# A change to a kernel

A Trainium2 kernel in raw Bass for eight cores. Each change is traced through the code before it is run; then its result is given, and at the end why.

## The inputs

From the reference program:

~~~python
kernel_name = 'mk_seq_postln_d1_jaxref_1024_0634b2'
def setup_inputs(seed: int = 0):
    np.random.seed(seed)
    _w = jnp.asarray
    def _L0_attn_setup():
        import jax, jax.numpy as jnp
        import numpy as np
        B, S, E, H, D = (2, 2048, 1024, 16, 64)
        key = jax.random.key(seed)
        ks = jax.random.split(key, 9)
        sc = 0.02
        return {'x': jax.random.normal(ks[0], (B, S, E), dtype=jnp.float32), 'Wq': jax.random.normal(ks[1], (H, E, D), dtype=jnp.float32) * sc, 'bq': jax.random.normal(ks[2], (H, D), dtype=jnp.float32) * sc, 'Wk': jax.random.normal(ks[3], (H, E, D), dtype=jnp.float32) * sc, 'bk': jax.random.normal(ks[4], (H, D), dtype=jnp.float32) * sc, 'Wv': jax.random.normal(ks[5], (H, E, D), dtype=jnp.float32) * sc, 'bv': jax.random.normal(ks[6], (H, D), dtype=jnp.float32) * sc, 'Wo': jax.random.normal(ks[7], (E, E), dtype=jnp.float32) * sc, 'bo': jax.random.normal(ks[8], (E,), dtype=jnp.float32) * sc}
    _L0_attn_in = _L0_attn_setup()
    def _L0_ffn_setup():
        import jax, jax.numpy as jnp
        import numpy as np
        DIM = 1024
        HIDDEN = 3072
        SCALE = 1.0 / 127.0
        def _dequant(w_int, dtype):
            return w_int.astype(dtype) * jnp.asarray(SCALE, dtype)
        key = jax.random.key(seed)
        k_x, k_g, k_u, k_d = jax.random.split(key, 4)
        x = jax.random.normal(k_x, (4, 2048, DIM), dtype=jnp.float32)
        w_gate = jax.random.randint(k_g, (HIDDEN, DIM), -127, 128, dtype=jnp.int32)
        w_up = jax.random.randint(k_u, (HIDDEN, DIM), -127, 128, dtype=jnp.int32)
        w_down = jax.random.randint(k_d, (DIM, HIDDEN), -127, 128, dtype=jnp.int32)
        return {'x': x, 'w_gate': w_gate, 'w_up': w_up, 'w_down': w_down}
    _L0_ffn_in = _L0_ffn_setup()
    _d = {
        "L0_attn_x": _L0_attn_in["x"],
        "L0_attn_Wq": _L0_attn_in["Wq"],
        "L0_attn_bq": _L0_attn_in["bq"],
        "L0_attn_Wk": _L0_attn_in["Wk"],
        "L0_attn_bk": _L0_attn_in["bk"],
        "L0_attn_Wv": _L0_attn_in["Wv"],
        "L0_attn_bv": _L0_attn_in["bv"],
        "L0_attn_Wo": _L0_attn_in["Wo"],
        "L0_attn_bo": _L0_attn_in["bo"],
        "L0_ffn_w_gate": _L0_ffn_in["w_gate"],
        "L0_ffn_w_up": _L0_ffn_in["w_up"],
        "L0_ffn_w_down": _L0_ffn_in["w_down"],
    }
    _x0 = _d["L0_attn_x"]
    _d["L0_attn_x"] = jax.random.normal(jax.random.fold_in(jax.random.key(seed), 1), (4, 4096, 1024), dtype=_x0.dtype)
    del _x0
    return _d
~~~

## The kernel

This version passes the check below. Parts that the changes do not touch are left out, as marked.

~~~python
import numpy as np
import ml_dtypes
from contextlib import ExitStack
import concourse.bass as bass
import concourse.mybir as mybir
from concourse.bass_utils import run_bass_kernel_spmd
F32 = mybir.dt.float32
BF16 = mybir.dt.bfloat16
I32 = mybir.dt.int32
AF = mybir.ActivationFunctionType
ALU = mybir.AluOpType
SEQ, EMB, NHEAD, DHEAD, HID = 4096, 1024, 16, 64, 3072
NPAIR, NEC, NHC = 8, 8, 24
NQ = 2048
NTC = SEQ // 128
# ... lines 16 to 58 stand in the diff
        self._attention()
        self._network()
    def _first_units(self):
        for i in range(8):
            self._unit('K', 0, i)
            self._unit('V', 0, 2 * i)
            self._unit('V', 0, 2 * i + 1)
            if i % 2:
                self._unit('Q', 0, i // 2)
            if 1 <= i <= 4:
# ... lines 69 to 150 stand in the diff
        def v(g, first, last):
            return [('V', g, i) for i in range(first, last)]
        def rows(qts):
            out = []
            for qt in qts:
                out += [('W', qt, 0), ('W', qt, 1)]
                if qt:
                    out.append(('T', qt - 1))
# ... lines 159 to 174 stand in the diff
            self.pe.append(('G', w))
# ... lines 176 to 196 stand in the diff
            if half:
                self._waves(*range(48, 96))
            for qt in range(8 * half, 8 * half + 8):
                self._unit('Y', qt, 0)
                if qt % 8:
                    self.dve.append(('N', 16 + qt - 1))
                self._unit('Y', qt, 1)
                self.act.append(('R', 16 + qt))
            self.dve.append(('N', 16 + qt))
    def _new(self, *unit):
        self.unit_no[unit] = len(self.units)
        self.units.append(unit)
# ... lines 209 to 215 stand in the diff
def build():
    nc = bass.Bass("TRN2", target_bir_lowering=False)
    es = ExitStack()
    d = {}
    for name, shape, dt in [
        ('x', (8, 128, NEC, 512), F32), ('xq', (NQ, EMB), F32),
        ('wq', (NPAIR, 128, NEC, 128), F32), ('wk', (NPAIR, 128, NEC, 128), F32),
        ('wv', (4, 128, NEC, 256), F32), ('wo', (128, NPAIR, EMB), F32),
        ('bq', (128, NPAIR), F32), ('bk', (128, NPAIR), F32),
# ... lines 225 to 232 stand in the diff
    es.enter_context(nc.sbuf_tensor('arena', [128, 207 * KB], mybir.dt.uint8))
    def place(name, kb, shape, dt):
        return nc.alloc_sbuf_tensor_at(name, list(shape), dt, offset=SBUF0 + int(kb * KB))
    o_allT = place('o_allT', 0, [128, NPAIR, NQ], BF16)
    x1T = place('x1T', 0, [128, NEC, NQ], BF16)
    xT = place('xT', 32, [128, NEC, SEQ], BF16)
    x1 = place('x1', 32, [128, 16, EMB], BF16)
# ... lines 240 to 268 stand in the diff
    st = place('st', 206.78125, [128, 2, 2, 6], F32)
    mv = place('mv', 206.875, [128, 2, 2], F32)
    ln_sb = place('ln_sb', 206.90625, [128, 2, 1], F32)
# ... lines 272 to 279 stand in the diff
        return (hc + 8) % NHC
    plan = Plan()
    ntile = len(plan.tiles)
    def sem(name):
# ... lines 284 to 290 stand in the diff
    sem_wv = [sem(f'sem_wv{i}') for i in range(2)]
    sem_wo = sem('sem_wo')
    sem_wgu = [sem(f'sem_wgu{i}') for i in range(4)]
    sem_wd = sem('sem_wd')
    sem_xq = [sem(f'sem_xq{i}') for i in range(2)]
    sem_unit = sem('sem_unit')
    sem_ev = sem('sem_ev')
    sem_s = sem('sem_s')
# ... lines 299 to 308 stand in the diff
    sem_ln = sem('sem_ln')
    sem_rs = sem('sem_rs')
    sem_n = sem('sem_n')
    sem_g = sem('sem_g')
    sem_u = sem('sem_u')
# ... lines 314 to 321 stand in the diff
            for name, dst in consts:
                sp.dma_start(dst[:], d[name]).then_inc(sem_const, 16)
            sp.wait_ge(sem_xin[7], 16)
            sp.dma_start(bo_sb[:], d['bo']).then_inc(sem_bo, 16)
            for qt in range(16):
                if qt < 2:
                    sp.wait_ge(sem_unit, plan.done('V', 3, 15))
                else:
                    sp.wait_ge(sem_ev, plan.done('W', qt - 2, 1))
                sp.dma_start(xq_sb[:, qt % 2], d['xq'][qt * 128:(qt + 1) * 128]).then_inc(
# ... lines 332 to 338 left out
        def _(pool):
            def load_qk(p):
                if p >= 2:
                    pool.wait_ge(sem_unit, plan.done('K', p - 2, 7))
                    pool.wait_ge(sem_unit, plan.done('Q', p - 2, 3))
                pool.dma_start(wk_sb[:, p % 2], d['wk'][p]).then_inc(sem_wk[p % 2], 16)
                pool.dma_start(wq_sb[:, p % 2], d['wq'][p]).then_inc(sem_wq[p % 2], 16)
            def load_v(g):
                if g >= 2:
                    pool.wait_ge(sem_unit, plan.done('V', g - 2, 15))
                pool.dma_start(wv_sb[:, g % 2], d['wv'][g]).then_inc(sem_wv[g % 2], 16)
            def load_x(b):
                pool.dma_start(xT[:, :, b * 512:(b + 1) * 512], d['x'][b]).then_inc(sem_xin[b], 16)
            def add_bias(qt):
                pool.wait_ge(sem_xq[qt % 2], 16 * (qt // 2 + 1))
                pool.tensor_add(xq_sb[:, qt % 2], xq_sb[:, qt % 2], bo_sb[:]).then_inc(sem_xqb, 1)
            def load_gu(i):
                if i >= 4:
                    pool.wait_ge(sem_u, plan.waves.index((i - 4, 1)) + 1)
# ... lines 358 to 367 stand in the diff
            pool.dma_start(wq_sb[:, 0], d['wq'][0]).then_inc(sem_wq[0], 16)
            for b in range(2, 8):
                load_x(b)
            load_qk(1)
            load_v(2)
            load_qk(2)
            load_qk(3)
# ... lines 375 to 381 stand in the diff
            add_bias(1)
            pool.wait_ge(sem_unit, plan.done('K', 7, 7))
# ... lines 384 to 399 stand in the diff
                               d['wd'][:, 4 * c:4 * c + 4]).then_inc(sem_wd, 16)
                load_gu(10 + c)
            for i in range(16, 2 * NHC):
# ... lines 403 to 442 stand in the diff
                out = ps[:].bitcast(BF16).rearrange("p (e k) -> p e k", k=128)
                for ec in range(NEC):
                    inst = pe.transpose(out[:, ec, :], x1[:, qt, ec * 128:(ec + 1) * 128], ident[:])
                return inst
            def down(unit, ps):
                _, qt, half = unit
                if qt % 8 == 0 and half == 0:
                    pe.wait_ge(sem_h, 48 * (qt // 8 + 1))
                    pe.wait_ge(sem_wd, 16 * 6)
                for hc in range(NHC):
                    inst = pe.matmul(ps[:], hT[:, hslot(hc), (qt % 8) * 128:(qt % 8 + 1) * 128],
                                     wd_sb[:, hc, half * 512:(half + 1) * 512],
# ... lines 455 to 461 stand in the diff
                if g >= 2:
                    pe.wait_ge(sem_exp, g - 1)
                for kc, c0, n in pieces:
                    for h in range(2):
                        r = slice(64 * h, 64 * h + 64)
                        inst = pe.matmul(ps_s[g % 2][:, h, c0:c0 + n],
                                         K2T[r, p % 2, kc * 128:(kc + 1) * 128],
# ... lines 469 to 511 stand in the diff
                bank, hc = ps_s[w % 2], i % NHC
                q1 = (i // NHC) * 1024 + half * 512
                if w < 2:
                    pe.wait_ge(sem_exp, ntile - 1 + w)
                if half == 0:
                    pe.wait_ge(sem_wgu[i % 4], 32 * (i // 4 + 1))
                if hc == 0:
                    pe.wait_ge(sem_ev, plan.done('T', q1 // 128 + 3))
                if w >= 2:
                    pe.wait_ge(sem_silu, w - 1)
                for ec in range(NEC):
                    inst = pe.matmul(bank[:, 0, :], wgb[:, i % 4, ec, :], x1T[:, ec, q1:q1 + 512],
                                     start=(ec == 0), stop=(ec == NEC - 1))
                inst.then_inc(sem_g, 1)
                if w >= 2:
                    pe.wait_ge(sem_h, w - 1)
                for ec in range(NEC):
                    inst = pe.matmul(bank[:, 1, :], wub[:, i % 4, ec, :], x1T[:, ec, q1:q1 + 512],
# ... lines 530 to 569 stand in the diff
                    act.activation(ln_sb[:, no % 2], mv[:, no % 2, 1:2], AF.Ln,
                                   bias=eps_sb[:]).then_inc(sem_ln, 1)
                    act.wait_ge(sem_ln, no + 1)
                    act.activation(rs[:, no % 2], ln_sb[:, no % 2], AF.Exp,
                                   scale=-0.5).then_inc(sem_rs, 1)
                else:
# ... lines 576 to 578 left out
                    act.activation(gs[:, no % 2], ps_s[no % 2][:, 0, :], AF.Silu,
                                   scale=1.0 / 127.0).then_inc(sem_silu, 1)
        @block.vector
        def _(dve):
            def project(unit, ps):
                kind, a, i = unit
                if kind == 'K':
                    dve.tensor_scalar(K2T[:, a % 2, i * 512:(i + 1) * 512], ps[:],
                                      bk_sb[:, a:a + 1], None, ALU.add).then_inc(sem_ev, 1)
                elif kind == 'Q':
# ... lines 589 to 615 stand in the diff
                    dve.wait_ge(sem_bn, 2 * norm + 2)
                    dve.bn_aggr(mv[:, norm % 2, :], st[:, norm % 2]).then_inc(sem_mv, 1)
            def rows_out(unit, ps, no):
                _, qt, half = unit
                cols = slice(half * 512, (half + 1) * 512)
                if half == 0:
                    dve.wait_ge(sem_xqb, qt + 1)
                    if qt >= 2:
                        dve.wait_ge(sem_n, qt - 1)
                dve.tensor_add(y1[:, qt % 2, cols], ps[:], xq_sb[:, qt % 2, cols]).then_inc(sem_ev, 1)
                dve.wait_ge(sem_ev, no + 1)
                statistics(y1[:, qt % 2, cols], half, qt)
            def down(unit, ps, no):
                _, qt, half = unit
                cols = slice(half * 512, (half + 1) * 512)
                if half == 0 and qt >= NY2:
                    dve.wait_ge(sem_y[qt % NY2], 16 * (qt // NY2))
                dve.scalar_tensor_tensor(y2[:, qt % NY2, cols], ps[:], FS2, x1[:, qt, cols],
                                         ALU.mult, ALU.add).then_inc(sem_ev, 1)
                dve.wait_ge(sem_ev, no + 1)
                statistics(y2[:, qt % NY2, cols], half, 16 + qt)
            dve.wait_ge(sem_const, 16 * len(consts))
            for what, no in plan.dve:
                if what == 'E':
                    unit, ps = plan.units[no], ps_u[no % 2]
                    dve.wait_ge(sem_unit, no + 1)
                    if unit[0] == 'W':
                        rows_out(unit, ps, no)
                    elif unit[0] == 'T':
                        qt = unit[1]
# ... lines 646 to 651 stand in the diff
                        project(unit, ps)
# ... lines 653 to 671 stand in the diff
                    if no < 16:
                        src, dst = y1[:, no % 2], x1[:, no]
                    else:
                        src = dst = y2[:, (no - 16) % NY2]
                    dve.tensor_scalar(dst, src, mv[:, no % 2, 0:1], rs[:, no % 2],
                                      ALU.subtract, ALU.mult).then_inc(sem_n, 1)
                else:
# ... lines 679 to 682 left out
                    if no == 48:
                        dve.wait_ge(sem_unit, plan.done('Y', 7, 1))
                    dve.tensor_mul(hT[:, hslot(i % NHC), q0:q0 + 512], ps_s[no % 2][:, 1, :],
                                   gs[:, no % 2]).then_inc(sem_h, 1)
    es.close()
    return nc
def _prep_shared(inp):
    bf = ml_dtypes.bfloat16
    Wq = np.asarray(inp['L0_attn_Wq'], np.float32)
    Wk = np.asarray(inp['L0_attn_Wk'], np.float32)
    Wv = np.asarray(inp['L0_attn_Wv'], np.float32)
    Wo = np.asarray(inp['L0_attn_Wo'], np.float32)
    bq = np.asarray(inp['L0_attn_bq'], np.float32)
    bk = np.asarray(inp['L0_attn_bk'], np.float32)
    bv = np.asarray(inp['L0_attn_bv'], np.float32)
# ... lines 698 to 701 left out
    def qk_tiles(W):
        fm = np.ascontiguousarray(np.transpose(W, (1, 0, 2)).reshape(EMB, EMB))
        out = np.empty((NPAIR, 128, NEC, 128), np.float32)
        for p in range(NPAIR):
            blk = fm[:, 128 * p:128 * (p + 1)]
            out[p] = blk.reshape(NEC, 128, 128).transpose(1, 0, 2)
        return np.ascontiguousarray(out)
    sh = {}
    sh['wq'] = qk_tiles(Wq)
    sh['wk'] = qk_tiles(Wk)
    vfm = np.transpose(Wv, (1, 0, 2)).reshape(EMB, EMB)
    v1 = vfm.reshape(NEC, 128, EMB).transpose(1, 0, 2)
    sh['wv'] = np.ascontiguousarray(
        v1.reshape(128, NEC, 4, 256).transpose(2, 0, 1, 3))
    sh['wo'] = np.ascontiguousarray(Wo.reshape(NPAIR, 128, EMB).transpose(1, 0, 2))
    sh['bq'] = np.ascontiguousarray(bq.reshape(NPAIR, 128).T)
    sh['bk'] = np.ascontiguousarray(bk.reshape(NPAIR, 128).T)
    sh['bo'] = np.ascontiguousarray(np.broadcast_to(bo.reshape(1, EMB), (128, EMB)))
    sh['bv'] = np.ascontiguousarray(np.broadcast_to(bv.reshape(1, EMB), (128, EMB)))
    sh['wg'] = np.ascontiguousarray(
        wg.reshape(NHC, 128, NEC, 128).transpose(0, 3, 2, 1))
# ... lines 723 to 733 stand in the diff
    return np.concatenate([np.arange(128 * c + 64 * r, 128 * c + 64 * r + 64) for c in range(NTC)])
def _key_order(r):
    own = np.arange(64 * r, 64 * r + 64)
# ... lines 737 to 743 stand in the diff
    sh = _prep_shared(inp)
    in_maps = []
    for c in range(8):
        s, r = c // 2, c % 2
        order = np.concatenate([128 * k + _key_order(r) for k in range(NTC)])
        m = dict(sh)
        m['x'] = np.ascontiguousarray(
            x[s][order].reshape(8, 512, NEC, 128).transpose(0, 3, 2, 1))
        m['xq'] = np.ascontiguousarray(x[s][own_rows(r)])
        m['mk'] = _mask(r)
        in_maps.append(m)
    nc = build()
    res = run_bass_kernel_spmd(nc, in_maps, core_ids=list(range(8)))
    out = np.empty((4, SEQ, EMB), np.float32)
    for c in range(8):
        out[c // 2, own_rows(c % 2)] = np.asarray(res.results[c]['y'])
    return out
~~~

## The check

Each version is built for the chip and then run in the instruction-level simulator with its race detector on. The run must end, and the outputs must be finite and agree with the reference within bounds. A version can fail by a data race, a semaphore race, a deadlock, NaN or inf, wrong values, a read of memory that it has not written, or a refusal by the build. The simulator fills memory that was never written with NaN and refuses most reads of bytes that still belong to an earlier tile.

## Change 1, to the kernel above

~~~diff
--- before.py
+++ after.py
@@ -16,43 +16,37 @@
 SCALE = 0.125
 FS2 = 1.0 / (127.0 * 127.0)
 EPS = 1e-5
-NSLOT = 12
-DIAG = 1.5
-LAG = 3
+NSLOT = 8
 NY2 = 4
 SBUF0 = 16512
 KB = 1024
 class Plan:
+    SIZE = dict(K=8, Q=8, V=8, W=8, Y=24, O=1, T=2)
     def __init__(self):
         self.tiles = []
         self.blocks = []
         self.block_tiles = []
+        self.block_of = []
         self.units = []
         self.unit_no = {}
         self.pe = []
         self.act = []
         self.dve = []
-        self.batches = []
-        self.batch_of = {}
         self.masked = {}
         for p in range(NPAIR):
             for t in range(4):
                 c = 8 * t
-                own = [[(kc, 0, 512)] for kc in range(c + 1)]
-                own += [[(c + 1, 0, 448), (c + 7, 448, 64)], [(c + 2, 0, 384), (c + 6, 384, 128)],
-                        [(c + 3, 0, 320), (c + 5, 320, 192)], [(c + 4, 0, 256)]]
+                own = [[(kc, 0, 512)] for kc in range(c + 2)]
+                own += [[(c + 2, 0, 384), (c + 6, 384, 128)], [(c + 3, 0, 384), (c + 7, 384, 128)],
+                        [(c + 4, 0, 256), (c + 5, 256, 256)]]
                 first = len(self.tiles)
                 for i, pieces in enumerate(own):
                     if i >= c:
                         self.masked[len(self.tiles)] = len(self.masked)
-                    self.tiles.append((p, t, pieces, sum(x[2] for x in pieces), i))
+                    self.tiles.append((p, t, pieces, i))
+                    self.block_of.append(len(self.blocks))
                 self.blocks.append((p, t))
                 self.block_tiles.append(range(first, len(self.tiles)))
-        for b, own in enumerate(self.block_tiles):
-            for i in range(0, len(own) - 1, 4):
-                group = list(own[i:i + 4] if i < len(own) - 5 else own[i:])
-                self.batch_of.update(dict.fromkeys(group, len(self.batches)))
-                self.batches.append((b, group))
         self.waves = [(i, half) for half in range(2) for i in range(4)]
         self.waves += [(i, half) for i in range(4, 2 * NHC) for half in range(2)]
         self._first_units()
@@ -69,82 +63,43 @@
                 self._unit('V', 1, i - 1)
     def _attention(self):
         n = len(self.tiles)
-        units = self._beside()
+        shares = self._shares()
         norms = {}
-        sums = []
-        todo = []
-        nxt = 0
-        def emptied(no):
-            while any(x[1] == no or x[0] == 'B' and self.unit_no['B', x[1][0]] == no for x in todo):
-                self.dve.append(todo.pop(0))
-        def fill(*u):
-            no = self._new(*u)
-            if no >= 2:
-                emptied(no - 2)
-            self.pe.append(('U', no))
-            if u[0] == 'B':
-                todo.extend(('B', (u[1], i)) for i in range(3))
-            else:
-                todo.append(('E', no))
-        def batch(g):
-            b, group = self.batches[nxt]
-            self.pe.append(('PV', nxt))
-            if group[-1] == self.block_tiles[b][-1]:
-                if b and ('B', (b - 1, 2)) in todo:
-                    i = todo.index(('B', (b - 1, 2))) + 1
-                    self.dve.extend(todo[:i])
-                    del todo[:i]
-                self.dve.append(('D', b))
-                sums.append((g, b))
-        def later(g):
-            while todo:
-                what, x = todo.pop(0)
-                self.dve.append((what, x))
-                if what == 'B':
-                    break
-                if self.units[x][0] == 'W' and self.units[x][2] == 1:
-                    norms.setdefault(g, []).append(self.units[x][1])
         for g in range(0, n, 2):
             for m in (g, g + 1):
-                p, t, _, _, place = self.tiles[m]
-                if place == 0:
-                    emptied(self.unit_no['K', p, 2 * t + 1])
-                    emptied(self.unit_no['Q', p, t])
                 self.pe.append(('S', m))
                 self.act.append(('X', m))
             self.act.extend(('R', qt) for qt in norms.get(g - 2, ()))
             for m in (g - 2, g - 1):
                 if m in self.masked:
                     self.dve.append(('M', m))
-            later(g)
             self.dve.extend(('N', qt) for qt in norms.get(g - 4, ()))
-            if nxt < len(self.batches) and self.batches[nxt][1][-1] <= g + 1 - LAG:
-                batch(g)
-                nxt += 1
-                continue
-            for _ in range(2):
-                if units and units[0][0] < g + 2:
-                    fill(*units.pop(0)[1])
-            if sums and sums[0][0] <= g - 2:
-                fill('B', sums.pop(0)[1])
-        assert not units, units
+            ends = g and self.tiles[g - 1][3] == 0
+            if ends:
+                self._products(g - 2)
+            for u, first, last in shares.get(g, ()):
+                if first == 0:
+                    self._new(*u)
+                no = self.unit_no[u]
+                self.pe.append(('U', (no, first, last)))
+                if last == self.SIZE[u[0]]:
+                    self.dve.append(('E', no))
+                    if u[0] == 'W' and u[2] == 1:
+                        norms.setdefault(g, []).append(u[1])
+            if g:
+                if not ends:
+                    self._products(g - 2)
+                self._products(g - 1)
         for m in (n - 2, n - 1):
             self.dve.append(('M', m))
-        assert not sums and not any(g >= n - 4 for g in norms)
-        while todo:
-            later(n)
-        for u in (('W', 4, 0), ('W', 4, 1)):
-            fill(*u)
-            later(n)
-        while nxt < len(self.batches):
-            batch(n)
-            nxt += 1
-        self._waves(0)
-        fill('B', sums[0][1])
-        self.dve.extend(todo)
-        self.act.append(('R', 4))
-        self.dve.append(('N', 4))
-    def _beside(self):
+        self.late = [qt for g in sorted(norms) for qt in norms[g] if g >= n - 4]
+        self.late_r = [qt for g in sorted(norms) for qt in norms[g] if g >= n - 2]
+    def _products(self, m):
+        self.pe.append(('P', m))
+        own = self.block_tiles[self.block_of[m]]
+        if m >= own[-2]:
+            self.dve.append(('D', (self.block_of[m], m - own[-2])))
+    def _shares(self):
         def kq(p):
             return [('K', p, 0), ('K', p, 1), ('Q', p, 0), ('K', p, 2), ('K', p, 3), ('Q', p, 1),
                     ('K', p, 4), ('K', p, 5), ('Q', p, 2), ('K', p, 6), ('K', p, 7), ('Q', p, 3)]
@@ -159,16 +114,42 @@
             return out
         beside = [(0, 66, kq(1) + v(1, 4, 10)), (66, 134, v(1, 10, 16) + kq(2)),
                   (134, 202, kq(3) + v(2, 0, 6)), (202, 270, v(2, 6, 12) + kq(4)),
-                  (270, 338, v(2, 12, 16) + kq(5) + v(3, 0, 2)), (338, 406, v(3, 2, 8) + kq(6)),
-                  (406, 438, v(3, 8, 16)), (438, 474, kq(7)[:9]), (474, 490, kq(7)[9:]),
-                  (492, 536, rows(range(4)) + [('T', 3)])]
-        out = []
+                  (270, 338, v(2, 12, 16) + kq(5) + v(3, 0, 3)), (338, 406, v(3, 3, 9) + kq(6)),
+                  (406, 486, v(3, 9, 16) + kq(7)), (488, 544, rows(range(7)))]
+        out = {}
         for first, last, units in beside:
-            at = [0.0]
-            for g in range(first, last):
-                at.append(at[-1] + (DIAG if g in self.masked else 1))
-            for i, u in enumerate(units):
-                out.append((first + max(j for j, x in enumerate(at) if x <= at[-1] * i / len(units)), u))
+            total = sum(self.SIZE[u[0]] for u in units)
+            steps = range(first, last, 2)
+            done = 0
+            units = list(units)
+            past = 0
+            for i, g in enumerate(steps):
+                room = total * (i + 1) // len(steps) - past
+                while room and units:
+                    size = self.SIZE[units[0][0]]
+                    if size < 8:
+                        share = size
+                    else:
+                        share = min(room, size - done)
+                    out.setdefault(g, []).append((units[0], done, done + share))
+                    done += share
+                    past += share
+                    room = max(room - share, 0)
+                    if done == size:
+                        units.pop(0)
+                        done = 0
+            assert not units
+        for b, own in enumerate(self.block_tiles[:-1]):
+            g = own[-1] // 2 * 2 + 4
+            while True:
+                here = out.setdefault(g, [])
+                at = [i for i, x in enumerate(here) if x[1] == 0]
+                if here and here[-1][2] == self.SIZE[here[-1][0][0]]:
+                    at.append(len(here))
+                if at:
+                    here.insert(at[0], (('O', b), 0, 1))
+                    break
+                g += 2
         return out
     def _waves(self, *ws):
         for w in ws:
@@ -176,21 +157,27 @@
             self.act.append(('G', w))
             self.dve.append(('H', w))
     def _network(self):
-        w = 1
-        for qt in range(5, 16):
-            if qt > 5:
+        n = len(self.tiles)
+        self._products(n - 2)
+        self._products(n - 1)
+        self.act.extend(('R', qt) for qt in self.late_r)
+        self.dve.extend(('N', qt) for qt in self.late)
+        w = 0
+        for qt in range(7, 16):
+            if qt > 7:
                 self._unit('T', qt - 2)
             self._unit('W', qt, 0)
+            if qt > 7:
+                self.dve.append(('N', qt - 1))
             self._unit('W', qt, 1)
+            if qt == 7:
+                self._unit('O', 31)
+            self._waves(w)
             self.act.append(('R', qt))
-            if qt > 5:
-                self.dve.append(('N', qt - 1))
-            if qt != 8:
-                self._waves(w)
-                w += 1
+            w += 1
+        self._unit('T', 14)
         self.dve.append(('N', 15))
         self._waves(w)
-        self._unit('T', 14)
         self._unit('T', 15)
         self._waves(*range(w + 1, 48))
         for half in range(2):
@@ -209,7 +196,7 @@
         return self.unit_no[unit]
     def _unit(self, *unit):
         u = self._new(*unit)
-        self.pe.append(('U', u))
+        self.pe.append(('U', (u, 0, self.SIZE[unit[0]])))
         self.dve.append(('E', u))
     def done(self, *unit):
         return self.unit_no[unit] + 1
@@ -225,8 +212,7 @@
         ('bo', (128, EMB), F32), ('bv', (128, EMB), F32),
         ('wg', (NHC, 128, NEC, 128), I32), ('wu', (NHC, 128, NEC, 128), I32),
         ('wd', (128, NHC, EMB), I32),
-        ('mk', (128, 64), BF16), ('ident', (128, 128), BF16),
-        ('ones_col', (128, 32), BF16), ('pick', (128, 128), BF16),
+        ('mk', (128, 128), BF16), ('ident', (128, 128), BF16),
     ]:
         d[name] = nc.dram_tensor(name, list(shape), dt, kind="ExternalInput").ap()
     y = nc.dram_tensor('y', [NQ, EMB], F32, kind="ExternalOutput").ap()
@@ -240,29 +226,25 @@
     y2 = place('y2', 64, [128, NY2, EMB], F32)
     wgb = place('wgb', 80, [128, 4, NEC, 128], BF16)
     wub = place('wub', 88, [128, 4, NEC, 128], BF16)
-    V2 = place('V2', 96, [128, 2, NTC, 256], BF16)
+    V2 = place('V2', 96, [128, 2, NTC, 4, 65], BF16)
     wo_sb = place('wo_sb', 96, [128, NPAIR, EMB], BF16)
     hT = place('hT', 96, [128, NHC, 1024], BF16)
-    K2T = place('K2T', 128, [128, 2, SEQ], BF16)
-    y1 = place('y1', 128, [128, 2, EMB], F32)
-    Q2T = place('Q2T', 144, [128, 2, NQ], BF16)
+    K2T = place('K2T', 129, [128, 2, SEQ], BF16)
+    y1 = place('y1', 129, [128, 2, EMB], F32)
+    Q2T = place('Q2T', 145, [128, 2, NQ], BF16)
     wd_sb = place('wd_sb', 144, [128, NHC, EMB], BF16)
-    wq_sb = place('wq_sb', 152, [128, 2, NEC, 128], BF16)
-    wk_sb = place('wk_sb', 156, [128, 2, NEC, 128], BF16)
-    wv_sb = place('wv_sb', 160, [128, 2, NEC, 256], BF16)
-    xq_sb = place('xq_sb', 160, [128, 2, EMB], F32)
-    PT = place('PT', 168, [128, NSLOT, 2, 512], BF16)
-    o_sb = place('o_sb', 192, [128, 512], F32)
-    rb_sb = place('rb_sb', 194, [128, 512], F32)
-    den_sb = place('den_sb', 196, [128, 512], BF16)
-    zeros = place('zeros', 197, [128, 512], BF16)
+    wq_sb = place('wq_sb', 153, [128, 2, NEC, 128], BF16)
+    wk_sb = place('wk_sb', 157, [128, 2, NEC, 128], BF16)
+    wv_sb = place('wv_sb', 161, [128, 2, NEC, 256], BF16)
+    xq_sb = place('xq_sb', 161, [128, 2, EMB], F32)
+    PT = place('PT', 169, [128, NSLOT, 2, 512], BF16)
+    o_nat = place('o_nat', 192, [128, 2, 4, 128], BF16)
     bv_sb = place('bv_sb', 198, [128, EMB], F32)
     gs = place('gs', 198, [128, 2, 512], BF16)
     bo_sb = place('bo_sb', 202, [128, EMB], F32)
-    pick_sb = place('pick_sb', 206, [128, 128], BF16)
-    ident = place('ident_sb', 206.25, [128, 128], BF16)
-    mask_sb = place('mask_sb', 206.5, [128, 64], BF16)
-    onescol = place('onescol', 206.625, [128, 32], BF16)
+    ident = place('ident_sb', 206, [128, 128], BF16)
+    mask_sb = place('mask_sb', 206.25, [128, 128], BF16)
+    rec = place('rec', 206.5, [128, 2, 2, 2], F32)
     bq_sb = place('bq_sb', 206.6875, [128, NPAIR], F32)
     bk_sb = place('bk_sb', 206.71875, [128, NPAIR], F32)
     eps_sb = place('eps_sb', 206.75, [128, 1], F32)
@@ -272,8 +254,7 @@
     rs = place('rs', 206.9375, [128, 2, 1], F32)
     ps_s = [es.enter_context(nc.psum_tensor(f'ps_s{i}', [128, 2, 512], F32)) for i in range(2)]
     ps_u = [es.enter_context(nc.psum_tensor(f'ps_u{i}', [128, 512], F32)) for i in range(2)]
-    ps_o = es.enter_context(nc.psum_tensor('ps_o', [128, 512], F32))
-    ps_den = es.enter_context(nc.psum_tensor('ps_den', [128, 512], F32))
+    ps_o = [es.enter_context(nc.psum_tensor(f'ps_o{i}', [128, 2, 2, 65], F32)) for i in range(2)]
     def own(ec, qt):
         return xT[:, ec, qt * 1024:(qt + 1) * 1024].rearrange("p (c k) -> p c k", k=128)[:, :, 0:64]
     def hslot(hc):
@@ -284,7 +265,7 @@
         return es.enter_context(nc.semaphore(name))
     sem_const = sem('sem_const')
     sem_bo = sem('sem_bo')
-    sem_zero = sem('sem_zero')
+    sem_preset = sem('sem_preset')
     sem_xin = [sem(f'sem_xin{i}') for i in range(8)]
     sem_wk = [sem(f'sem_wk{i}') for i in range(2)]
     sem_wq = [sem(f'sem_wq{i}') for i in range(2)]
@@ -299,10 +280,8 @@
     sem_exp = sem('sem_exp')
     sem_mask = sem('sem_mask')
     sem_pv = sem('sem_pv')
-    sem_den = sem('sem_den')
-    sem_o = sem('sem_o')
-    sem_rb = sem('sem_rb')
-    sem_on = sem('sem_on')
+    sem_rec = [sem(f'sem_rec{i}') for i in range(2)]
+    sem_o = [sem(f'sem_o{i}') for i in range(2)]
     sem_xqb = sem('sem_xqb')
     sem_bn = sem('sem_bn')
     sem_mv = sem('sem_mv')
@@ -314,8 +293,7 @@
     sem_silu = sem('sem_silu')
     sem_h = sem('sem_h')
     sem_y = [sem(f'sem_y{i}') for i in range(NY2)]
-    consts = [('bq', bq_sb), ('bk', bk_sb), ('bv', bv_sb), ('mk', mask_sb), ('pick', pick_sb),
-              ('ones_col', onescol), ('ident', ident)]
+    consts = [('bq', bq_sb), ('bk', bk_sb), ('bv', bv_sb), ('mk', mask_sb), ('ident', ident)]
     with nc.Block() as block:
         @block.sync
         def _(sp):
@@ -358,10 +336,11 @@
                 hc = i % NHC
                 pool.dma_start(wgb[:, i % 4], d['wg'][hc]).then_inc(sem_wgu[i % 4], 16)
                 pool.dma_start(wub[:, i % 4], d['wu'][hc]).then_inc(sem_wgu[i % 4], 16)
-            pool.memset(zeros[:], 0.0).then_inc(sem_zero, 1)
-            pool.memset(eps_sb[:], EPS).then_inc(sem_zero, 1)
             pool.dma_start(wk_sb[:, 0], d['wk'][0]).then_inc(sem_wk[0], 16)
             load_x(0)
+            pool.memset(eps_sb[:], EPS).then_inc(sem_preset, 1)
+            for a in range(2):
+                pool.memset(V2[:, a, :, :, 64:65], 1.0).then_inc(sem_preset, 1)
             load_v(0)
             load_x(1)
             load_v(1)
@@ -375,7 +354,7 @@
             load_v(3)
             for p in range(4, NPAIR):
                 load_qk(p)
-            pool.wait_ge(sem_pv, plan.batch_of[plan.block_tiles[4 * 5 + 3][-1]] + 1)
+            pool.wait_ge(sem_pv, plan.block_tiles[4 * 5 + 3][-1] + 1)
             pool.dma_start(wo_sb[:], d['wo']).then_inc(sem_wo, 16)
             pool.wait_ge(sem_bo, 16)
             add_bias(0)
@@ -384,16 +363,14 @@
             pool.wait_ge(sem_unit, plan.done('Q', 7, 3))
             for i in range(4):
                 load_gu(i)
-            for qt in range(2, 9):
+            for qt in range(2, 12):
                 add_bias(qt)
             for i in range(4, 8):
-                add_bias(i + 5)
                 load_gu(i)
-            for qt in range(13, 16):
-                add_bias(qt)
+                add_bias(i + 8)
             load_gu(8)
             load_gu(9)
-            pool.wait_ge(sem_pv, len(plan.batches))
+            pool.wait_ge(sem_pv, ntile)
             pool.wait_ge(sem_n, 16)
             for c in range(6):
                 pool.dma_start(wd_sb[:, 4 * c:4 * c + 4],
@@ -403,40 +380,51 @@
                 load_gu(i)
         @block.tensor
         def _(pe):
-            def project(unit, ps):
+            def project(unit, ps, first, last):
                 kind, a, i = unit
                 if kind == 'K':
-                    pe.wait_ge(sem_wk[a % 2], 16 * (a // 2 + 1))
-                    if a == 0:
-                        pe.wait_ge(sem_xin[i], 16)
-                    for ec in range(NEC):
+                    if first == 0:
+                        pe.wait_ge(sem_wk[a % 2], 16 * (a // 2 + 1))
+                        if a == 0:
+                            pe.wait_ge(sem_xin[i], 16)
+                    for ec in range(first, last):
                         inst = pe.matmul(ps[:], wk_sb[:, a % 2, ec, :],
                                          xT[:, ec, i * 512:(i + 1) * 512],
                                          start=(ec == 0), stop=(ec == NEC - 1))
                 elif kind == 'Q':
-                    pe.wait_ge(sem_wq[a % 2], 16 * (a // 2 + 1))
-                    for ec in range(NEC):
+                    if first == 0:
+                        pe.wait_ge(sem_wq[a % 2], 16 * (a // 2 + 1))
+                    for ec in range(first, last):
                         inst = pe.matmul(ps[:].rearrange("p (c k) -> p c k", k=64),
                                          wq_sb[:, a % 2, ec, :], own(ec, i),
                                          start=(ec == 0), stop=(ec == NEC - 1))
                 else:
-                    pe.wait_ge(sem_wv[a % 2], 16 * (a // 2 + 1))
-                    for h in range(2):
+                    if first == 0:
+                        pe.wait_ge(sem_wv[a % 2], 16 * (a // 2 + 1))
+                    for j in range(2 * first, 2 * last):
+                        h, ec = j // NEC, j % NEC
                         c = 2 * i + h
-                        for ec in range(NEC):
-                            inst = pe.matmul(ps[:, h * 256:(h + 1) * 256],
-                                             xT[:, ec, c * 128:(c + 1) * 128],
-                                             wv_sb[:, a % 2, ec, :],
-                                             start=(ec == 0), stop=(ec == NEC - 1))
+                        inst = pe.matmul(ps[:, h * 256:(h + 1) * 256],
+                                         xT[:, ec, c * 128:(c + 1) * 128],
+                                         wv_sb[:, a % 2, ec, :],
+                                         start=(ec == 0), stop=(ec == NEC - 1))
                 return inst
-            def rows_out(unit, ps):
+            def rows_out(unit, ps, first, last):
                 _, qt, half = unit
-                pe.wait_ge(sem_wo, 16)
-                pe.wait_ge(sem_on, 4 * 7 + qt // 4 + 1)
-                for hdc in range(NPAIR):
+                if first == 0:
+                    pe.wait_ge(sem_wo, 16)
+                    pe.wait_ge(sem_ev, plan.done('O', 4 * 7 + qt // 4))
+                for hdc in range(first, last):
                     inst = pe.matmul(ps[:], o_allT[:, hdc, qt * 128:(qt + 1) * 128],
                                      wo_sb[:, hdc, half * 512:(half + 1) * 512],
                                      start=(hdc == 0), stop=(hdc == NPAIR - 1))
+                return inst
+            def block_out(b, ps):
+                for i in range(2):
+                    pe.wait_ge(sem_o[i], b + 1)
+                out = ps[:].bitcast(BF16)
+                for i in range(4):
+                    inst = pe.transpose(out[:, i * 128:(i + 1) * 128], o_nat[:, b % 2, i, :], ident[:])
                 return inst
             def transposed(qt, ps):
                 pe.wait_ge(sem_n, qt + 1)
@@ -455,7 +443,7 @@
                                      start=(hc == 0), stop=(hc == NHC - 1))
                 return inst
             def scores(g):
-                p, t, pieces, _, place = plan.tiles[g]
+                p, t, pieces, place = plan.tiles[g]
                 if place == 0:
                     pe.wait_ge(sem_ev, plan.done('K', p, 2 * t + 1))
                     pe.wait_ge(sem_ev, plan.done('Q', p, t))
@@ -469,43 +457,27 @@
                                          Q2T[r, p % 2, (t + 1) * 512 - n:(t + 1) * 512],
                                          start=True, stop=True, tile_position=(64 * h, 0))
                 inst.then_inc(sem_s, 1)
-            def products(n):
-                b, group = plan.batches[n]
-                p, t = plan.blocks[b]
-                last = plan.block_tiles[b][-1]
-                if plan.tiles[group[0]][4] == 0:
+            def products(g):
+                p, t, pieces, place = plan.tiles[g]
+                b = plan.block_of[g]
+                if place == 0:
                     pe.wait_ge(sem_ev, plan.done('V', p // 2, 4 * t + 3))
                     if b:
-                        pe.wait_ge(sem_o, b)
-                        pe.wait_ge(sem_den, b)
-                for g in group:
-                    if g in plan.masked:
-                        pe.wait_ge(sem_mask, plan.masked[g] + 1)
-                    else:
-                        pe.wait_ge(sem_exp, g + 1)
-                    for kc, c0, n in plan.tiles[g][2]:
+                        for i in range(2):
+                            pe.wait_ge(sem_o[i], b)
+                if g in plan.masked:
+                    pe.wait_ge(sem_mask, plan.masked[g] + 1)
+                else:
+                    pe.wait_ge(sem_exp, g + 1)
+                for kc, c0, n in pieces:
+                    for i in range(n // 128):
+                        qt = 4 - n // 128 + i
                         for h in range(2):
-                            v0 = (p % 2) * 128 + 64 * h
-                            pe.matmul(ps_o[64 * h:64 * h + 64, 512 - n:512],
-                                      V2[:, (p // 2) % 2, kc, v0:v0 + 64],
-                                      PT[:, g % NSLOT, h, c0:c0 + n],
-                                      start=(kc == 0), stop=(g == last),
-                                      tile_position=(0, 64 * h), skip_group_check=True)
-                for g in group:
-                    place = plan.tiles[g][4]
-                    for kc, c0, n in plan.tiles[g][2]:
-                        for h in range(2):
-                            r = 64 * h + 32 * (place % 2)
-                            inst = pe.matmul(ps_den[r:r + 32, 512 - n:512], onescol[:],
-                                             PT[:, g % NSLOT, h, c0:c0 + n],
-                                             start=(place < 2 and n == 512), stop=(g == last),
-                                             tile_position=(0, r), skip_group_check=True)
-                    if t == 0 and place == 0:
-                        for h in range(2):
-                            r = 64 * h + 32
-                            inst = pe.matmul(ps_den[r:r + 32, :], onescol[:], zeros[:],
-                                             start=True, stop=False,
-                                             tile_position=(0, r), skip_group_check=True)
+                            inst = pe.matmul(ps_o[qt // 2][:, qt % 2, h, :],
+                                             PT[:, g % NSLOT, h, c0 + 128 * i:c0 + 128 * i + 128],
+                                             V2[:, (p // 2) % 2, kc, 2 * (p % 2) + h, :],
+                                             start=(kc == 0 and qt % 2 == 0 and h == 0),
+                                             stop=(kc == 8 * t + 2 * qt + 1), skip_group_check=True)
                 inst.then_inc(sem_pv, 1)
             def wave(w):
                 i, half = plan.waves[w]
@@ -530,40 +502,40 @@
                                      start=(ec == 0), stop=(ec == NEC - 1))
                 inst.then_inc(sem_u, 1)
             pe.wait_ge(sem_const, 16 * len(consts))
-            pe.wait_ge(sem_zero, 2)
+            pe.wait_ge(sem_preset, 3)
             for what, no in plan.pe:
                 if what == 'U':
+                    no, first, last = no
                     unit, ps = plan.units[no], ps_u[no % 2]
-                    if no >= 2:
+                    if first == 0 and no >= 2:
                         pe.wait_ge(sem_ev, no - 1)
-                    if unit[0] == 'B':
-                        pe.wait_ge(sem_den, unit[1] + 1)
-                        inst = pe.matmul(ps[:], pick_sb[:], den_sb[:], start=True, stop=True)
+                    if unit[0] == 'O':
+                        inst = block_out(unit[1], ps)
                     elif unit[0] == 'W':
-                        inst = rows_out(unit, ps)
+                        inst = rows_out(unit, ps, first, last)
                     elif unit[0] == 'T':
                         inst = transposed(unit[1], ps)
                     elif unit[0] == 'Y':
                         inst = down(unit, ps)
                     else:
-                        inst = project(unit, ps)
-                    inst.then_inc(sem_unit, 1)
+                        inst = project(unit, ps, first, last)
+                    if last == plan.SIZE[unit[0]]:
+                        inst.then_inc(sem_unit, 1)
                 elif what == 'S':
                     scores(no)
-                elif what == 'PV':
+                elif what == 'P':
                     products(no)
                 else:
                     wave(no)
         @block.scalar
         def _(act):
-            act.wait_ge(sem_zero, 2)
+            act.wait_ge(sem_preset, 3)
             for what, no in plan.act:
                 if what == 'X':
-                    cols = plan.tiles[no][3]
                     act.wait_ge(sem_s, no + 1)
                     if no >= NSLOT:
-                        act.wait_ge(sem_pv, plan.batch_of[no - NSLOT] + 1)
-                    act.activation(PT[:, no % NSLOT, :, 0:cols], ps_s[no % 2][:, :, 0:cols], AF.Exp,
+                        act.wait_ge(sem_pv, no - NSLOT + 1)
+                    act.activation(PT[:, no % NSLOT], ps_s[no % 2][:], AF.Exp,
                                    scale=SCALE).then_inc(sem_exp, 1)
                 elif what == 'R':
                     act.wait_ge(sem_mv, no + 1)
@@ -589,27 +561,20 @@
                     dve.tensor_scalar(Q2T[:, a % 2, i * 512:(i + 1) * 512], ps[:],
                                       bq_sb[:, a:a + 1], None, ALU.add).then_inc(sem_ev, 1)
                 else:
-                    bias = bv_sb[:, a * 256:(a + 1) * 256].unsqueeze(1)
-                    dve.tensor_add(V2[:, a % 2, 2 * i:2 * i + 2, :],
-                                   ps[:].rearrange("p (c f) -> p c f", c=2),
-                                   bias.broadcast_to([128, 2, 256])).then_inc(sem_ev, 1)
-            def normalised(b, part):
-                p, t = plan.blocks[b]
-                no = plan.unit_no['B', b]
-                if part < 2:
-                    cols = slice(part * 256, part * 256 + 256)
-                    if part == 0:
-                        dve.wait_ge(sem_unit, no + 1)
-                        if b:
-                            dve.wait_ge(sem_on, b)
-                    inst = dve.reciprocal(rb_sb[:, cols], ps_u[no % 2][:, cols])
-                    inst.then_inc(sem_rb if part == 0 else sem_ev, 1)
-                else:
-                    dve.wait_ge(sem_rb, b + 1)
-                    dve.wait_ge(sem_ev, no + 1)
-                    dve.wait_ge(sem_o, b + 1)
-                    dve.tensor_mul(o_allT[:, p, t * 512:(t + 1) * 512], o_sb[:],
-                                   rb_sb[:]).then_inc(sem_on, 1)
+                    bias = bv_sb[:, a * 256:(a + 1) * 256].rearrange("p (h f) -> p h f", f=64)
+                    dve.tensor_add(V2[:, a % 2, 2 * i:2 * i + 2, :, 0:64],
+                                   ps[:].rearrange("p (c h f) -> p c h f", c=2, f=64),
+                                   bias.unsqueeze(1).broadcast_to([128, 2, 4, 64])).then_inc(sem_ev, 1)
+            def normalised(b, i):
+                own = plan.block_tiles[b]
+                dve.wait_ge(sem_pv, own[-2 + i] + 1)
+                dve.reciprocal(rec[:, i], ps_o[i][:, :, :, 64]).then_inc(sem_rec[i], 1)
+                if b >= 2:
+                    dve.wait_ge(sem_unit, plan.done('O', b - 2))
+                dve.wait_ge(sem_rec[i], b + 1)
+                dve.tensor_mul(o_nat[:, b % 2, 2 * i:2 * i + 2, :].rearrange("p q (h f) -> p q h f", f=64),
+                               ps_o[i][:, :, :, 0:64],
+                               rec[:, i].unsqueeze(3).broadcast_to([128, 2, 2, 64])).then_inc(sem_o[i], 1)
             def statistics(row, half, norm):
                 dve.bn_stats(st[:, norm % 2, half, :], row).then_inc(sem_bn, 1)
                 if half == 1:
@@ -646,6 +611,10 @@
                         dve.tensor_copy(x1T[:, :, qt * 128:(qt + 1) * 128],
                                         ps[:].bitcast(BF16).rearrange("p (e k) -> p e k", k=128)
                                         ).then_inc(sem_ev, 1)
+                    elif unit[0] == 'O':
+                        p, t = plan.blocks[unit[1]]
+                        dve.tensor_copy(o_allT[:, p, t * 512:(t + 1) * 512],
+                                        ps[:].bitcast(BF16)[:, 0:512]).then_inc(sem_ev, 1)
                     elif unit[0] == 'Y':
                         down(unit, ps, no)
                     else:
@@ -653,19 +622,12 @@
                 elif what == 'M':
                     dve.wait_ge(sem_exp, no + 1)
                     for kc, c0, n in plan.tiles[no][2]:
-                        part = PT[:, no % NSLOT, :, c0:c0 + 64]
+                        k = 64 + 64 * (kc % 2)
+                        part = PT[:, no % NSLOT, :, c0:c0 + k]
                         inst = dve.tensor_mul(part, part,
-                                              mask_sb[:].unsqueeze(1).broadcast_to([128, 2, 64]))
+                                              mask_sb[:, 128 - k:128].unsqueeze(1).broadcast_to([128, 2, k]))
                     inst.then_inc(sem_mask, 1)
                 elif what == 'D':
-                    done = plan.batch_of[plan.block_tiles[no][-1]] + 1
-                    dve.wait_ge(sem_pv, done)
-                    if no:
-                        dve.wait_ge(sem_unit, plan.done('B', no - 1))
-                        dve.wait_ge(sem_on, no)
-                    dve.tensor_copy(den_sb[:], ps_den[:]).then_inc(sem_den, 1)
-                    dve.tensor_copy(o_sb[:], ps_o[:]).then_inc(sem_o, 1)
-                elif what == 'B':
                     normalised(*no)
                 elif what == 'N':
                     dve.wait_ge(sem_rs, no + 1)
@@ -723,11 +685,6 @@
     sh['wu'] = np.ascontiguousarray(
         wu.reshape(NHC, 128, NEC, 128).transpose(0, 3, 2, 1))
     sh['wd'] = np.ascontiguousarray(wd.T.reshape(NHC, 128, EMB).transpose(1, 0, 2))
-    sh['ones_col'] = np.ones((128, 32), bf)
-    pick = np.zeros((128, 128), bf)
-    pick[0:64:32, 0:64] = 1
-    pick[64:128:32, 64:128] = 1
-    sh['pick'] = pick
     sh['ident'] = np.eye(128, dtype=bf)
     return sh
 def own_rows(r):
@@ -737,7 +694,9 @@
     return np.concatenate([own, (own + 64) % 128])
 def _mask(r):
     keys, rows = _key_order(r), np.arange(64 * r, 64 * r + 64)
-    return np.ascontiguousarray((keys[:, None] <= rows[None, :]).astype(ml_dtypes.bfloat16))
+    seen = np.zeros((128, 128), ml_dtypes.bfloat16)
+    seen[:, 64:] = keys[:, None] <= rows[None, :]
+    return seen
 def kernel(**inputs):
     inp = {k: np.asarray(v) for k, v in inputs.items()}
     x = np.asarray(inp['L0_attn_x'], np.float32)
~~~

### Trace

1. Hunks in order.
- Constants and Plan: NSLOT 12→8. The diagonal tiles are repacked to 512 columns. The batches and the `B` unit go; SIZE, share slicing and the `O` unit arrive.
- `_network`: W starts at 7, waves at 0.
- Inputs: `mk` becomes 128 wide; `pick` and `ones_col` go.
- PSUM: ps_o is now two tensors of [128,2,2,65].
- Semaphores: sem_preset, sem_rec[2] and sem_o[2].
- Pool, PE, ACT and DVE: new presets, sliced projections, query-major products, `normalised`, the O copy and the mask by parity. Host: `_mask`.

2. SBUF bytes. V2 is 2·32·4·65·2 = 33280 B, so 96..128.5. K2T is 129..145, Q2T ..153, wq ..157, wk ..161, wv and xq 161..169, PT 169..185 and o_nat 192..194. The mask is 206.25..206.5, and rec is 32 B before bq at 206.6875. wd_sb is 144..192 and clears o_nat. There is no unintended static collision.

3. Do the timed overlaps hold? wo_sb at 96..112 lies inside V2[0], which ends at 112.25. Pairs 4 and 5 are its last readers, and the load waits for `plan.block_tiles[4 * 5 + 3][-1] + 1` = 408 products. y1 at 129..137 is exactly K2T[0], last read by pair 6 (tiles 408..475), while W starts at step 488. hT slot 8 at 112..114 touches V2[1], but wave 0 follows P(543) on PE, and MATMULs complete in order. y1 overlaps slots 16..20, so hc 8..12, first at wave 16. T15 has waited `sem_n` 16 on PE before wave 10. wd waits `sem_pv` 544 and `sem_n` 16, which covers K2T's last KiB, Q2T, PT and xq.

4. Tiles. A block has c+5 tiles: 5, 13, 21, 29, so 68 per pair and 544 in all. Every tile sums to 512 columns, so the full-width exp reads only written PSUM. For c+2 and c+6 the queries are the last 384 and 128. An odd chunk c+3 also gets 384, whose first 64 queries precede the keys; k = 128 multiplies them by the zero half, then the diagonal. An even chunk takes `mask_sb[:, 64:128]`. Mask pieces are disjoint (0:128 and 384:512 in the c+3, c+7 tile). The values are right.

5. Products. lhsT is PT [128 keys, 128 queries], rhs is V2 [128, 65], and out is [128, 65] fp32. Four groups share one bank. `start` occurs only at kc 0, qt even, h 0, the first write of each bank in a block. The PSUM page of the Trainium skill says the others then find clear bits and overwrite, which is the allowed idiom. `stop` for qt 3 comes at c+7, before c+4 and c+5; the skill gives `last_mm` no effect, and group checking is skipped.

6. Is ps_o[0] read too early? qt 0 and 1 end with chunk c+3, which is in own[-2]. D(b,0) waits `own[-2 + i] + 1`. The last tile has n = 256 and writes qt 2 and 3 only, in ps_o[1]. If each tensor sits in its own bank, DVE and PE do not collide. Two 1040 B tensors packed without bank padding would straddle a bank, and the printed code does not show how `psum_tensor` pads. That stays a residual doubt. The next block waits both `sem_o[i]` ≥ b before the start matmuls, which also orders the rewriting of rec.

7. Ones column: Pool memsets `V2[:, a, :, :, 64:65]`, PE waits `sem_preset` 3, and DVE writes 0:64 only. The groups that reuse a slot keep the ones. The bias view [128,2,4,64] matches output and PSUM. `tensor_mul` has one PSUM input and three free dims. Pool never touches PSUM.

8. Units split over steps. Units share ps_u[no%2], and O is inserted only where an entry starts at 0 or the last one is complete, so no unit is cut by another and E order equals number order. Could room go negative? T (2) with room 1 overshoots by 1, but the next target grows by at least 4. Only one unit is open at a time.

9. Deadlines. V(3,9) to V(3,15) and then K/Q for pair 7: 152 work over 40 steps. At step 476, 133 is done, past Q(7,2) at 128, while t=3 begins at tile 515. V(3,11) is done near 420, with P(426) at 428; V(3,15) is done near 436 against tile 447. Overwrites: kq(3) begins at step 134 after S(135), pair 1's last. V(2,·) begins near 180, after P(135). V(3,0) comes after P(271).

10. O units. Block 28 ends at tile 480, so O28 goes at step 484, where Q(7,3) completes and gives a boundary; W0 starts at 488. O29 comes near 496, and W4, at work 70 of 124, near 518. O30 comes near 518, before W8. O31 is placed before W12. D(b) waits O(b-2): D(5,0) at tile 84 against O3 near 70. No circular wait appears. O needs D(b,1), one step or more earlier on DVE.

11. Norms. W(0,1) ends at step 494, N0 is at 498, and T0 at 502. W(5,1) ends at 534, N5 is at 538, and T5 at 542. W(6,1) ends at 542, so both late lists hold 6, emitted in `_network` before W7. `rows_out(7)` needs N5, and `rows_out(8)` needs N6. N7 follows the evacuation of W(8,0), before W9. There is no DVE wait for an increment that stands later in its own stream.

12. Pool at the end. add_bias runs to 11, then load_gu(4) waits for wave 4 (sem_u 5), which follows W11. Then add_bias(12) is followed by gu(5) on wave 5 after W12, and so on to add_bias(15) after wave 7. Wave 8 needs gu(4), already issued. Wave 4 needs T7, placed at qt 9. This is consistent.

13. PT slots: X(m) waits P(m-8), issued several steps before; step g runs P(g-2) and P(g-1). In the `ends` case P(g-2) precedes the units, and D(b,1) precedes their E, so P(g-1) at place 0 finds `sem_o`. o_nat is rewritten only after O(b-2) on `sem_unit`. The transposes write 512 bf16 columns, and the copy reads exactly `[:, 0:512]`.

14. Weighing: no fault is found. The riskiest new access is DVE's read of ps_o[0] while PE finishes the block, closed by `dve.wait_ge(sem_pv, own[-2 + i] + 1)` with n = 256 in the last tile. What remains is the bank placement of ps_o and the early `stop`. The forecast is that the version passes.

Verdict before the run: it passes the check (chance of passing: 85 in 100).

### Result

The version passed the check.

## Why change 1 passed

A near version deadlocked:

~~~text
DeadlockException: Deadlock detected!
simulate(): machine quiescent with 5 timeline(s) still parked — deadlock:
  Core 0: DVE waits for PL, PL waits for PE, PE waits for DVE.
  Core 0: DVE is stuck at I-16026 (EventSemaphore, just before kernel.py:592): sem_xqb (Sem135) is 10 and must be >= 11. PL I-238 (TensorTensor, kernel.py:332) would add 1, but comes 4 instructions after I-234, where PL is stuck; 5 more instructions would add to it.
[cut]
~~~

From that version to this one:

~~~diff
--- before.py
+++ after.py
@@ -364,11 +364,9 @@
             for i in range(4):
                 load_gu(i)
-            for qt in range(2, 9):
+            for qt in range(2, 12):
                 add_bias(qt)
             for i in range(4, 8):
-                add_bias(i + 5)
                 load_gu(i)
-            for qt in range(13, 16):
-                add_bias(qt)
+                add_bias(i + 8)
             load_gu(8)
             load_gu(9)
~~~

Both the code and the message give the rule. Pool runs its stream in order, so each `add_bias` that PE needs in order to reach a wave must stand before the `load_gu` that waits for that wave.

`load_gu(4)` waits for `plan.waves.index((0, 1)) + 1` = 5 on `sem_u`, which means wave 4. `_network` puts wave 0 after W(7,1), so wave 4 follows W(11,1). DVE evacuates W(qt,0) only after `dve.wait_ge(sem_xqb, qt + 1)`, and PE's later units wait on that evacuation through `sem_ev`.

The near version issues `add_bias` for 0 to 8, then `add_bias(9)`, then `load_gu(4)`. That makes ten increments. Its message agrees: `sem_xqb` is 10 and must be at least 11, the increment sits behind the place where Pool is stuck, Pool waits for PE and PE waits for DVE. The named wait is W10's. The message does not print Pool's stuck wait, but its counts fit only the one in `load_gu(4)`: after that wait, I-234, two DMAs, the `sem_xq` wait of `add_bias(10)` and then its add make the four instructions up to I-238, and the five further increments are those of `add_bias` 11 to 15.

Here `for qt in range(2, 12)` gives twelve increments before `load_gu(4)`, enough for W11. `add_bias(i + 8)` then follows each load. 12 stands after the wait for wave 4 and before the wait of `load_gu(5)` for wave 5, which follows W12. 15 stands after the wait for wave 7 and before `load_gu(8)`, which waits for wave 9, after W15. Wave 8 is the first to read `load_gu(4)`'s weights.

The trace in hindsight. The forecast was right. Step 12 decided the place where the near version broke: twelve biases before `load_gu(4)`, wave 4 after W11, then one bias per load up to 15. Step 14 named the `ps_o` read as the riskiest access, while the known near failure lay in the Pool order that step 12 had closed. Step 6 left open how `psum_tensor` places two 1040-byte tensors; the pass shows that the checker found no conflict there and settles nothing about the chip. Step 5's early `stop` is likewise accepted by the checker, and the PSUM page gives `last_mm` no effect on hardware.

To carry over. When waves are moved relative to row units, recount for each blocking weight load on Pool how many bias increments precede it, and compare with the last row unit that PE must pass before the wave that the load waits for.
